# A change to a kernel

A Trainium2 kernel in raw Bass. Each change is traced through the code before it is run; then its result is given, and at the end why.

## The inputs

From the reference program:

~~~python
kernel_name = 'mk_gnn_ffn_d2_gnn_r16_5592f5'
~~~

The reference program's inputs, by name, type and shape:

~~~text
x: float32 [3125, 256]
src: int32 [103125]
dst: int32 [103125]
L0_gnn_W: float32 [4, 64, 256]
L0_gnn_att: float32 [4, 128]
L0_ffn_sW1: float32 [256, 256]
L0_ffn_sb1: float32 [256]
L0_ffn_sW2: float32 [256, 128]
L0_ffn_sb2: float32 [128]
L0_ffn_sW3: float32 [128, 256]
L0_ffn_sb3: float32 [256]
L0_ffn_eW1: float32 [4, 256, 128]
L0_ffn_eb1: float32 [4, 128]
L0_ffn_eW2: float32 [4, 128, 64]
L0_ffn_eb2: float32 [4, 64]
L0_ffn_eW3: float32 [4, 64, 256]
L0_ffn_eb3: float32 [4, 256]
L0_ffn_gW: float32 [256, 4]
L0_ffn_gb: float32 [4]
L1_gnn_W1: float32 [256, 256]
L1_gnn_b1: float32 [256]
L1_gnn_W2: float32 [256, 256]
L1_gnn_b2: float32 [256]
L1_gnn_a: float32 [1]
L1_ffn_attention_mask: float32 [8, 1, 1, 256]
L1_ffn_wr: float32 [256, 1]
L1_ffn_br: float32 [1]
L1_ffn_w1: float32 [256, 1024]
L1_ffn_b1: float32 [1024]
L1_ffn_w2: float32 [1024, 256]
L1_ffn_b2: float32 [256]
~~~

## The kernel

This version passes the check below. Parts that the changes do not touch are left out, as marked.

~~~python
import concourse.bass as bass
from concourse import mybir
from contextlib import ExitStack, contextmanager
import itertools
FP32 = mybir.dt.float32
BF16 = mybir.dt.bfloat16
FP32R = mybir.dt.float32r
I32 = mybir.dt.int32
ALU = mybir.AluOpType
ACT = mybir.ActivationFunctionType
AXX = mybir.AxisListType.X
N = 3125
P = 125
T = N // P
U = 5
F = 256
KF = F // 128
HEADS = 4
DH = F // HEADS
# ... lines 20 to 38 left out
D1 = DH + 1
ZW = DH + 2
Z1 = ZW + 1
W3 = 3 * D1
# ... lines 43 to 75 left out
        def sem(name):
            sems.append(own.enter_context(nc.semaphore(name)))
            return sems[-1]
# ... lines 79 to 146 left out
def edges_and_projection_phase(k):
# ... lines 148 to 152 left out
    with scope(nc, k) as (sb, pb, sem):
        X = k.X
        zs = k.arena[:, :].bitcast(FP32).rearrange("p (t s) -> p t s", t=T)[:, :, 0:HEADS * Z1]
# ... lines 156 to 227 left out
        with nc.Block() as block:
            @block.sync
            def _(sp):
# ... lines 231 to 247 left out
                for i in range(U):
                    sp.wait_ge(z_done, U * (i + 1))
                    for lo_, hi_ in SPLIT:
                        sp.dma_start(k.z_dram[i * U:(i + 1) * U, lo_:hi_].rearrange("t p h c -> p t (h c)"),
                                     zs[lo_:hi_, i * U:(i + 1) * U, :]).then_inc(z_stored, 16)
# ... lines 253 to 259 left out
            def _(pool):
# ... lines 261 to 279 left out
                for gg in range(2 * U):
                    g.tensor_copy(k.iota_rep[:, gg, :, :], k.iota_row[:, :].unsqueeze(2).to_broadcast([128, P, 2]))
# ... lines 282 to 288 left out
            def _(dve):
# ... lines 290 to 304 left out
                v.memset(zs.rearrange("p t (h c) -> p t h c", h=HEADS)[:, :, :, ZW:Z1], 1.0)
# ... lines 306 to 325 left out
                v.tensor_tensor(out=lower[:, :, :], in0=heads[:, :, 0:KSEG],
                                in1=thr[:, :, :].rearrange("p e j -> p (e j)").unsqueeze(2).to_broadcast([P, NB, KSEG]), op=ALU.is_lt)
# ... lines 328 to 358 left out
                v.tensor_tensor(out=more[:, :], in0=more[:, :], in1=span1[:, 0:1].to_broadcast([P, U]), op=ALU.max)
# ... lines 360 to 363 left out
                both = zs.rearrange("p t (h c) -> p t c h", h=HEADS)
# ... lines 365 to 400 left out
            def _(act):
# ... lines 402 to 414 left out
                def transposed(i):
                    for b, tiles in enumerate(BANKS):
# ... lines 417 to 420 left out
                        a.activation(HT[:, i % 2, :, tiles[0] * P:(tiles[0] + n) * P].rearrange("p q (u c) -> p u q c", c=P),
                                     ps_t[:, b, 0:n * KF * P].rearrange("p (u q c) -> p u q c", u=n, c=P), ACT.Copy).then_inc(ht_ready, 1)
                def z_out(i):
                    for t in range(i * U, (i + 1) * U):
                        act.wait_ge(z_ready, t + 1)
                        a.activation(zs.rearrange("p t (h c) -> p t h c", h=HEADS)[:, t, :, 0:ZW],
                                     ps_z[0:P, t % 3, 0:HEADS * ZW].rearrange("p (h c) -> p h c", h=HEADS), ACT.Copy).then_inc(z_done, 1)
                roots(0)
                act.wait_ge(wt_psum, 1)
                a.activation(wT[:, :, :, 2:ZW], ps_w[:, :, :].rearrange("p q (h c) -> p q h c", h=HEADS), ACT.Copy)
                a.activation(wT[:, :, :, 0:2], ps_z[:, 0, 0:WAC].rearrange("p (q j h) -> p q h j", q=KF, j=2), ACT.Copy)
# ... lines 432 to 444 left out
                a.activation(esT[:, :, :].rearrange("r j p -> r (j p)"), ps_t[0:HEADS * T, 0, 0:2 * P], ACT.Copy)
# ... lines 446 to 506 left out
def cut_keys(nc, v, low, win, rel, rq_i, rq_f, rq, lo):
    for j in range(U):
        v.scalar_tensor_tensor(out=rel[:, j, :], in0=low[:, j:j + 1].to_broadcast([P, WIN]), scalar=-float(G * N),
# ... lines 510 to 512 left out
    v.drain()
    v.tensor_copy(rq_f[:, :, :], rq_i[:, :, :])
    v.drain()
    v.scalar_tensor_tensor(out=lo[:, :, :], in0=rq_f[:, :, :], scalar=-float(P), in1=rel[:, :, :], op0=ALU.mult, op1=ALU.add)
    v.tensor_scalar(rq[:, :, :], rq_f[:, :, :], -1.0, float(P), ALU.max, ALU.min)
    v.drain()
def transpose_cuts(t_, k, rq, lo, ps_q, ps_l):
    for j in range(U):
        for c in range(2):
            n = 2 * j + c
            for cut, ps in ((rq, ps_q), (lo, ps_l)):
                last = t_.matmul(ps[:, n // 4, (n % 4) * P:(n % 4 + 1) * P], cut[:, j, c * 128:(c + 1) * 128], k.ident_bf[0:P, 0:P],
                                 start=True, stop=True)
    return last
def cut_pieces(cut, ps):
    for b in range(3):
        n = min(2, U - 2 * b)
        yield (cut[:, 2 * b * T:(2 * b + n) * T, :, :].rearrange("p (j b) g c -> p j c (b g)", j=n),
               ps[:, b, 0:2 * n * P].rearrange("p (j c x) -> p j c x", j=n, c=2))
def copy_cut(v, cut, ps):
    for out, piece in cut_pieces(cut, ps):
        v.tensor_copy(out, piece)
def copy_cut_act(a, cut, ps):
    for out, piece in cut_pieces(cut, ps):
        a.activation(out, piece, ACT.Copy)
HB = [(0, 1, 2), (3, 4)]
PAIR = [0, 1, 2, 0, 1]
BACK = [2, 2, 5, 3, 3]
TQ = 4
NTB = (T + TQ - 1) // TQ
def zparts(k):
    return zrows(k)[:, :, :, :, 0:W3].rearrange("p t h e (c d) -> p t h e c d", c=3)
def zrows(k):
    return k.arena[:, :].rearrange("p (t h e s) -> p t h e s", t=T, h=HEADS, e=2)
def staged_from(n):
    j, rest = divmod(n, U * U)
    block, w = divmod(rest, U)
    row = min(block * QB, N - ST_ROWS)
    col = (j * U + w) * P - (128 - P if w == U - 1 else 0)
    return row, col, block * QB - row, (j * U + w) * P - col, (j * U + w) * P, block * QB
def fetch_transposed(k, sp, n, slot):
    row, col = staged_from(n)[0:2]
    first = k.counts[row, col:col + 128]
    if n >= ST_SLOTS:
        sp.wait_ge(k.st_out[n % ST_SLOTS], 32 * (n // ST_SLOTS))
    sp.dma_start_transpose(slot, bass.AP(first.tensor, first.offset, [[N, ST_ROWS], [1, 128]])).then_inc(k.st_in[n % ST_SLOTS], 16)
def store_transposed(k, sp, n, slot):
    off_row, off_col, d0, s0 = staged_from(n)[2:]
    sp.wait_ge(k.st_in[n % ST_SLOTS], 16 * (n // ST_SLOTS + 1))
    for lo_, hi_ in SPLIT:
        sp.dma_start(k.countsT[d0 + lo_:d0 + hi_, s0:s0 + QB],
                     slot[off_col + lo_:off_col + hi_, off_row:off_row + QB]).then_inc(k.st_out[n % ST_SLOTS], 16)
def staged(n):
    return [len(range(slot, n, ST_SLOTS)) for slot in range(ST_SLOTS)]
def wait_staged(k, sp, n):
    for slot, uses in enumerate(staged(n)):
        if uses:
            sp.wait_ge(k.st_out[slot], 32 * uses)
def count_slot(k, n):
    at = T * QB + 7 + (n % ST_SLOTS) * ST_ROWS
    return k.kinds_all[:, at:at + ST_ROWS]
def count_phase(k):
    nc = k.nc
    v, a, t_ = nc.vector, nc.scalar, nc.tensor
    with scope(nc, k) as (sb, pb, sem):
        hots = U * U * 2 * P * 2
        hot = k.x_mem[:, :, :].rearrange("p t f -> p (t f)").bitcast(BF16)[:, 0:hots].rearrange("p (u g e r c) -> p u g e r c", u=U, g=U, e=2, c=2)
        row_hot, col_hot = hot[:, :, :, 0, :, :], hot[:, :, :, 1, :, :]
        blk = [k.blk, k.kinds_mem[:, 0:T * QB].rearrange("p (t d) -> p t d", t=T)]
        eye_at = T * QB + 7 + ST_SLOTS * ST_ROWS
        minus_eye = k.kinds_mem[:, eye_at:eye_at + P]
        u_dst = sb("u_dst", [P, T, HEADS], FP32)
        m_dst = sb("m_dst", [P, T, HEADS], FP32)
        src_exp = sb("src_exp", [P, T, HEADS, 2], FP32)
        zs = k.arena[:, :].bitcast(FP32).rearrange("p (t s) -> p t s", t=T)[:, :, 0:HEADS * Z1]
        fulls = k.num_mem[:, 0:2 * HEADS * 2 * D1].rearrange("p (a h e d) -> p a h e d", a=2, h=HEADS, e=2)
        HALF_Z = HEADS * D1
        ps = pb("ps_hist", [128, 3, 2, 512], FP32)
        ps_r = pb("ps_rest", [128, 2, 512], FP32)
        hot_done, hist_done, blk_done = sem("hot_done"), sem("hist_done"), sem("blk_done")
# ... lines 593 to 598 stand in the diff
            return fulls[:, bass.ds(t % 2, 1), :, :, :].rearrange("p a h e d -> p (a h) e d")
        def zpart(t, c):
            return zparts(k)[:, bass.ds(t, 1), :, :, c, :].rearrange("p a h e d -> p (a h e) d")
        with nc.Block() as block:
            @block.gpsimd
            def _(pool):
                nc.gpsimd.tensor_scalar(minus_eye, k.ident_bf[0:P, 0:P], -1.0, None, ALU.mult)
                nc.gpsimd.drain().then_inc(eye_set, 1)
                clear_past(k, pool)
            @block.vector
            def _(dve):
                top_b = k.top[:, :].unsqueeze(1).to_broadcast([P, T, HEADS])
                v.tensor_tensor(out=src_exp[:, :, :, 0], in0=k.es[:, :, :], in1=top_b, op=ALU.subtract)
                v.tensor_tensor(out=u_dst[:, :, :], in0=k.ed[:, :, :], in1=top_b, op=ALU.add)
                v.tensor_scalar(k.es_mask[:, :, :], k.es[:, :, :], MASK_SCALE, None, ALU.mult)
                v.drain()
                v.tensor_scalar(src_exp[:, :, :, 1], src_exp[:, :, :, 0], 0.01, None, ALU.mult)
                v.tensor_scalar(k.dst_exp[:, :, :, 1], u_dst[:, :, :], 0.01, None, ALU.mult)
                v.drain()
                v.tensor_tensor(out=m_dst[:, :, :], in0=u_dst[:, :, :], in1=k.dst_exp[:, :, :, 1], op=ALU.max)
                v.drain()
                v.tensor_tensor(out=k.dst_exp[:, :, :, 0], in0=u_dst[:, :, :], in1=m_dst[:, :, :], op=ALU.subtract)
                v.tensor_tensor(out=k.dst_exp[:, :, :, 1], in0=k.dst_exp[:, :, :, 1], in1=m_dst[:, :, :], op=ALU.subtract)
                v.drain().then_inc(terms_done, 1)
                def scale(t):
# ... lines 624 to 633 stand in the diff
                            dve.wait_ge(hist_done, U * (i - 1) + u + 1)
                        if u == 1:
                            if first:
                                dve.wait_ge(exps_done, 1)
                            scale(i)
                        v.tensor_tensor(out=hot[:, u, :, :, :, :].rearrange("q g e r c -> q (g e) r c"), in0=k.iota_rep[:, :, :, :],
                                        in1=k.cutG[:, bass.ds(i * U + u, 1), :, :, :].rearrange("q a g e c -> q (a g e) c").unsqueeze(2)
                                        .to_broadcast([128, 2 * U, P, 2]), op=ALU.is_equal).then_inc(hot_done, 1)
                hots(0, True)
                hots(1, False)
# ... lines 644 to 649 stand in the diff
                    dve.wait_ge(k.mask_done, sum(GROUPS[m]))
                    upper_kinds(k, m)
                    v.drain()
                    lower_kinds(k, m).then_inc(k.kinds_done, GROUPS[m][1])
                v.drain()
            @block.scalar
            def _(act):
                act.sem_inc(blk_done, U)
                act.wait_ge(terms_done, 1)
                a.activation(src_exp[:, :, :, :], src_exp[:, :, :, :], ACT.Exp)
                a.activation(k.dst_exp[:, :, :, :], k.dst_exp[:, :, :, :], ACT.Exp)
                a.drain().then_inc(exps_done, 1)
                def hist_out(j, w, u):
                    act.wait_ge(hist_done, U * (U * j + w) + u + 1)
                    for b, groups in enumerate(HB):
                        n = len(groups) * G
                        last = a.activation(
# ... lines 667 to 675 stand in the diff
                        act.wait_ge(rest_done[c - 1], t + 1)
                        a.activation(zpart(t, c).rearrange("p (b x) d -> p b x d", b=2),
                                     ps_r[0:P, :, 0:HALF_Z].rearrange("p b (x d) -> p b x d", d=D1), ACT.Copy).then_inc(part_done[c], 1)
                def tile(j, w, early=None):
                    i = U * j + w
                    for u in range(U):
                        hist_out(j, w, u)
                        if u == 0:
# ... lines 684 to 693 stand in the diff
                    with act.Fori(1, U if j < U - 1 else U - EARLY) as w:
                        tile(j, w)
                act.wait_ge(k.ed_first, 32)
                act.wait_ge(blk_stored, 32 * U + 32)
                for m in range(EARLY):
                    tile(U - 1, U - EARLY + m, m)
                part(T - 1, 2)
            @block.tensor
            def _(pe):
                def histogram(i, u):
                    pe.wait_ge(hot_done, U * i + u + 1)
                    pe.wait_ge(blk_done, U * i + u + 1 - BACK[u] + U)
                    for b, groups in enumerate(HB):
                        for s, gg in enumerate(groups):
                            for c in range(2):
                                last = t_.matmul(ps[0:P, PAIR[u], b, s * P:(s + 1) * P],
                                                 col_hot[:, u, gg, :, c], row_hot[:, u, gg, :, c],
                                                 start=(c == 0), stop=(c == 1))
                    last.then_inc(hist_done, 1)
                def rest(i, c):
                    if c == 0:
                        pe.wait_ge(scaled, i + 1)
                        if not isinstance(i, int):
                            pe.wait_ge(part_done[2], i)
                    pe.wait_ge(part_done[c], i + 1)
                    for b in range(2):
                        t_.matmul(ps_r[0:P, b, 0:HALF_Z], k.ident[0:P, 0:P],
                                  full(i)[:, 2 * b:2 * b + 2, :, :].rearrange("p h e d -> p (h e d)"), start=True, stop=False)
                        for part in range(c + 1):
                            last = t_.matmul(ps_r[0:P, b, 0:HALF_Z], minus_eye, zpart(i, part)[:, 4 * b:4 * b + 4, :],
                                             start=False, stop=(part == c))
                    last.then_inc(rest_done[c], 1)
                def tile(i):
                    for u in range(U):
                        histogram(i, u)
                        if u == 1 and not isinstance(i, int):
                            rest(i - 1, 1)
                        if u == 3:
                            rest(i, 0)
                pe.wait_ge(eye_set, 1)
                tile(0)
                with pe.Fori(1, T) as i:
                    tile(i)
                rest(T - 1, 1)
            @block.sync
            def _(sp):
                sp.sem_inc(blk_stored, 64)
                for lo_, hi_ in SPLIT:
                    sp.dma_start(k.ed_b[lo_:hi_, :, :],
                                 k.ed_dram[:, (U - 1) * U:T, :].rearrange("h t p -> h (t p)").unsqueeze(0).to_broadcast([hi_ - lo_, HEADS, QB]))\
                        .then_inc(k.ed_first, 16)
                for j in range(U - 1):
                    sp.wait_ge(blk_done, U * U * (j + 1) + U)
                    sp.wait_ge(blk_stored, 32 * j + 64)
                    for lo_, hi_ in SPLIT:
                        sp.dma_start(k.counts[:, j * QB:(j + 1) * QB].rearrange("(t p) d -> p t d", p=P)[lo_:hi_],
                                     blk[j % 2][lo_:hi_, :, :]).then_inc(blk_stored, 16)
                    if j < U - 2:
                        sp.wait_ge(blk_stored, 32 * j + 96)
                    for n in range(ST_EACH * j, min(ST_EACH * (j + 1), ST_COUNT)):
                        fetch_transposed(k, sp, n, count_slot(k, n))
                        if n >= ST_LAG:
                            store_transposed(k, sp, n - ST_LAG, count_slot(k, n - ST_LAG))
                    if j == U - 3:
                        for n in range(ST_COUNT - ST_LAG, ST_COUNT):
                            store_transposed(k, sp, n, count_slot(k, n))
def more_windows_phase(k, r):
    nc = k.nc
    v, t_, g = nc.vector, nc.tensor, nc.gpsimd
    with scope(nc) as (sb, pb, sem):
        low_i = sb("w_low_i", [P, U], I32)
        low = sb("w_low", [P, U], FP32)
        seg_i = sb("w_seg_i", [P, U], I32)
        keys = U * WIN
        win, rel, rq_i, rq_f = (k.kinds_mem[:, c * 2 * keys:(c + 1) * 2 * keys].bitcast(I32 if c == 2 else FP32).rearrange("p (u w) -> p u w", u=U)
                                for c in range(4))
        rq, lo = (k.kinds_mem[:, (8 + c) * keys:(9 + c) * keys].rearrange("p (u w) -> p u w", u=U) for c in range(2))
        ps_q = pb("w_ps_q", [128, 3, 512], FP32)
        ps_l = pb("w_ps_l", [128, 3, 512], FP32)
        consts, seg_ready, cut_ready, cut_psum = sem("w_consts"), sem("w_seg"), sem("w_cut"), sem("w_cut_psum")
# ... lines 774 to 831 left out
def more_counts_phase(k):
    nc = k.nc
    v, t_ = nc.vector, nc.tensor
    with scope(nc) as (sb, pb, sem):
# ... lines 836 to 843 left out
        with nc.Block() as block:
# ... lines 845 to 856 left out
            def _(dve):
                with dve.Fori(0, T) as i:
                    for u in range(U):
                        for cut, hot in ((k.rowG, row_hot), (k.colG, col_hot)):
                            v.tensor_tensor(out=hot[:, :, :, :], in0=k.iota_rep[:, 0:U, :, :],
                                            in1=cut[:, bass.ds(i * U + u, 1), :, :].rearrange("q a g c -> q (a g) c").unsqueeze(2)
                                            .to_broadcast([128, U, P, 2]), op=ALU.is_equal)
# ... lines 864 to 889 left out
def transpose_counts_phase(k, name, counts, countsT, with_max, plane):
    nc = k.nc
    v, t_ = nc.vector, nc.tensor
    with scope(nc) as (sb, pb, sem):
# ... lines 894 to 900 left out
        with nc.Block() as block:
            @block.sync
            def _(sp):
                sp.sem_inc(stored, 16)
                if with_max:
                    for h in range(HEADS):
                        sp.dma_start(es_row[:, h, :].rearrange("q (t p) -> q t p", p=P),
                                     k.es_dram[:, h, :].unsqueeze(0).to_broadcast([P, T, P])).then_inc(es_loaded, 16)
# ... lines 909 to 923 left out
            def _(dve):
                if with_max:
                    dve.wait_ge(es_loaded, 16 * HEADS)
                with dve.Fori(0, T) as i:
# ... lines 928 to 934 left out
                    if with_max:
                        v.tensor_scalar(absent[:, :], tr[:, :], 0.0, -BIG, ALU.is_equal, ALU.mult)
                        v.drain()
                        for h in range(HEADS):
                            v.tensor_tensor_reduce(out=junk[:, :], in0=es_row[:, h, :], in1=absent[:, :], scale=1.0,
# ... lines 940 to 948 left out
def gat_attend_phase(k, name, planes):
# ... lines 950 to 955 left out
    with scope(nc) as (sb, pb, sem):
# ... lines 957 to 963 left out
        zt = k.kinds_mem[:, 2 * R1 * N:2 * (R1 * N + RC * D1)].bitcast(FP32).rearrange("p (r c) -> p r c", r=RC)
        e1 = k.kinds_mem[:, 0:2 * R1 * N].bitcast(FP32).rearrange("p (r n) -> p r n", r=R1)
        e2 = k.X[:, :, :].rearrange("p t f -> p (t f)")[:, 0:R2 * N].rearrange("p (r n) -> p r n", r=R2)
        sums = k.arena[0:D1, 8 * N:10 * N].bitcast(FP32)
# ... lines 968 to 977 left out
        with nc.Block() as block:
            @block.sync
            def _(sp):
# ... lines 981 to 984 left out
                with sp.Fori(0, HEADS) as h:
                    sp.wait_ge(exp_done, 2 * TT * h + 2)
                    for j in range(2):
                        sp.dma_start(row_b[:, bass.ds(h % 2, 1), j, :].rearrange("p a n -> p (a n)"),
                                     k.rows_dram[j, bass.ds(h, 1)].rearrange("a t p -> a (t p)").to_broadcast([P, N])).then_inc(row_in, 16)
                    for t in range(TT):
                        sp.wait_ge(pv_done, TT * h + t + 1 - last_use(t, RC, TT) + TT)
                        sp.dma_start(cnt[:, t % RC, :], planes[t // T][(t % T) * P:(t % T + 1) * P, :]).then_inc(cz_in[t % RC], 16)
                        sp.dma_start(zt[:, t % RC, :], k.z_dram[t % T, :, bass.ds(h, 1), 2:Z1].rearrange("p a c -> p (a c)")).then_inc(cz_in[t % RC], 16)
            @block.vector
            def _(dve):
# ... lines 996 to 1009 left out
                def back(h, r):
                    n = min(7, T - 7 * r)
                    dve.wait_ge(back_psum, NR * h + r + 2)
                    v.tensor_copy(k.acc[:, bass.ds(h, 1), 7 * r:7 * r + n, :].rearrange("p a t c -> p (a t c)"),
                                  ps_t[0:P, 0:n * D1]).then_inc(back_out, 1)
# ... lines 1015 to 1030 left out
            def _(act):
# ... lines 1032 to 1037 left out
                a.activation(rowsT[:, :, :], ps[0:HEADS * T, 0:2, 0:P], ACT.Copy)
                a.drain().then_inc(rowsT_ready, 1)
                def head_sums(h):
                    for c in range(NC):
# ... lines 1042 to 1045 left out
                        a.activation(sums[:, 512 * c:512 * c + n], ps[0:D1, c, 0:n], ACT.Copy).then_inc(head_out, 1)
                def head(h, first):
                    if not first:
                        a.drain()
                    a.activation(es_now[:, 0, :], k.es[:, :, bass.ds(h, 1)].rearrange("p t a -> p (t a)"), ACT.Copy)
                    a.activation(es_now[:, 1, :], k.es[:, :, bass.ds(h, 1)].rearrange("p t a -> p (t a)"), ACT.Copy, scale=0.01)
# ... lines 1052 to 1070 left out
            def _(pe):
# ... lines 1072 to 1075 left out
                def back(h, r):
# ... lines 1077 to 1079 left out
                    for s in range(min(7, T - 7 * r)):
                        t = 7 * r + s
                        last = t_.transpose(ps_t[0:P, s * D1:(s + 1) * D1], sums[:, t * P:(t + 1) * P], k.ident[0:D1, 0:D1])
                    last.then_inc(back_psum, 1)
                def head(h, first):
                    for t in range(TT):
# ... lines 1086 to 1088 left out
                        for c in range(NC):
# ... lines 1090 to 1092 left out
                            last = t_.matmul(ps[0:D1, c, 0:n], zt[:, t % RC, :], e1[:, t % R1, 512 * c:512 * c + n],
# ... lines 1094 to 1102 left out
def gat_finish_phase(k):
    nc = k.nc
    v = nc.vector
    with scope(nc) as (sb, pb, sem):
# ... lines 1107 to 1110 left out
        with nc.Block() as block:
# ... lines 1112 to 1115 left out
            def _(dve):
# ... lines 1117 to 1120 left out
                for h in range(HEADS):
                    v.tensor_tensor(out=k.acc[:, h, :, 0:DH], in0=k.acc[:, h, :, 0:DH],
                                    in1=den[:, h, :].unsqueeze(2).to_broadcast([P, T, DH]), op=ALU.mult)
# ... lines 1124 to 1136 left out
EARLY = 2
# ... lines 1138 to 1143 left out
def mask_tile(k, h, t, slot):
    return k.nc.scalar.activation(kinds_of(k)[:, slot, 0, :], k.ed_b[:, h, :], ACT.Relu, scale=MASK_SCALE, bias=k.es_mask[:, t, h:h + 1])
# ... lines 1146 to 1156 left out
def head_shares(v, k):
    v.tensor_scalar(k.den[:, :, :, :], k.num[:, :, :, DH:D1], 1e-16, None, ALU.max)
# ... lines 1159 to 1161 left out
    v.tensor_tensor(out=k.num[:, :, :, 0:DH], in0=k.num[:, :, :, 0:DH], in1=k.den[:, :, :, :].to_broadcast([P, HEADS, U, DH]), op=ALU.mult)
# ... lines 1163 to 1167 left out
def gat_separable_phase(k):
# ... lines 1169 to 1178 left out
    with scope(nc, k) as (sb, pb, sem):
# ... lines 1180 to 1200 left out
        with nc.Block() as block:
# ... lines 1202 to 1205 left out
            def _(sp):
                sp.sem_inc(group_done, NM - 1)
                sp.sem_inc(bank_free, 2 * U)
                def load_ed(j, h):
                    for lo_, hi_ in SPLIT:
                        sp.dma_start(ed_b[lo_:hi_, h, :],
                                     k.ed_dram[h, bass.ds(j * U, U), :].rearrange("(a t) p -> a (t p)", a=1).to_broadcast([hi_ - lo_, QB]))\
# ... lines 1213 to 1248 left out
            def _(act):
                def scaled(b, h, some):
                    q = HEADS * b + h
                    for u in some:
# ... lines 1253 to 1257 left out
                        a.activation(slope[:, u, :], ps[0:P, BANK[h % 2][u], WP:WP + W3], ACT.Copy,
                                     scale=k.dst_exp[:, bass.ds(U * data(b) + u, 1), h, 1:2].rearrange("p a e -> p (a e)")).then_inc(slope_done, 1)
                def masks(b, h, m, part, first):
                    t0, n = GROUPS[m]
                    if first and h == 0 and m < EARLY:
# ... lines 1263 to 1278 left out
                def block_masks(b, first):
                    for h in range(HEADS):
                        before = None if first and h == 0 else (b, h - 1) if h else (b - 1, HEADS - 1)
                        for m in range(NM):
                            n = GROUPS[m][1]
                            if m == 1 and before:
                                masks(b, h, m, (0, 2), first)
                                scaled(*before, SHARED)
                                masks(b, h, m, (2, n), first)
                                scaled(*before, OWN)
# ... lines 1289 to 1293 left out
                scaled(U - 1, HEADS - 1, ORDER)
            @block.vector
            def _(dve):
                def make_kinds(b, h, m):
                    q = HEADS * b + h
                    t0, n = GROUPS[m]
                    if h == 0 and not isinstance(b, int):
# ... lines 1301 to 1318 left out
                def add_parts(h):
                    v.tensor_tensor(out=num[:, h, :, :], in0=both[:, :, 0:D1], in1=both[:, :, D1:2 * D1], op=ALU.add)
                    v.drain()
                    v.tensor_tensor(out=num[:, h, :, :], in0=num[:, h, :, :], in1=both[:, :, 2 * D1:W3], op=ALU.add)
# ... lines 1323 to 1388 left out
def moe_phase(k):
# ... lines 1390 to 1399 left out
    with scope(nc, k) as (sb, pb, sem):
# ... lines 1401 to 1465 left out
        with nc.Block() as block:
# ... lines 1467 to 1533 left out
            def _(dve):
# ... lines 1535 to 1546 left out
                def bc(s):
                    return s[:, :].unsqueeze(2).to_broadcast([P, U, EX])
# ... lines 1549 to 1668 left out
            def _(act):
# ... lines 1670 to 1674 left out
                def copies(i):
                    for b, tiles in enumerate(BANKS):
                        act.wait_ge(t_ready, 3 * i + b + 1)
                        n = len(tiles)
                        a.activation(HT[:, :, tiles[0] * P:(tiles[0] + n) * P].rearrange("p q (u c) -> p u q c", c=P),
                                     ps_t[:, b, 0:n * KF * P].rearrange("p (u q c) -> p u q c", u=n, c=P), ACT.Copy).then_inc(ht_ready, 1)
                def layers(i, lines):
# ... lines 1682 to 1702 left out
                    a.activation(gT[:, 0:4 * P], ps_t[0:GR, 0, 0:4 * P], ACT.Copy)
                    a.activation(gT[:, 4 * P:QB], ps_t[0:GR, 1, 0:P], ACT.Copy)
# ... lines 1705 to 1714 left out
                def hi_row(i, u):
                    if u == 0:
                        act.wait_ge(top_split, i + 1)
                    a.activation(k.pa[:, bass.ds(i * U + u, 1), F:2 * F].rearrange("p a f -> p (a f)"), top[:, u, :], ACT.Copy)
# ... lines 1719 to 1872 left out
    def __init__(self, sb, sem, name, tiles, take, groups, memory=None):
        self.T, self.take, self.NT = tiles, take, groups
# ... lines 1875 to 1911 left out
def choice_round(dve, v, k, s, r):
    low = 32 - BITS * (r + 1)
    if r:
        v.tensor_tensor(out=s.bits[:, :], in0=k.step[:, r, :], in1=s.now[:, :].to_broadcast([P, NQ - 1]), op=ALU.bitwise_xor)
        v.drain()
    levels = (s.bits[:, :] if r else k.step[:, 0, :]).bitcast(FP32)
    v.tensor_tensor(out=s.ge[:, :, :], in0=s.wcol[:, :].unsqueeze(1).to_broadcast([P, NQ - 1, s.T]),
                    in1=levels.unsqueeze(2).to_broadcast([P, NQ - 1, s.T]), op=ALU.is_ge)
# ... lines 1920 to 1941 left out
def choice_places(dve, v, k, s, pos, ids, memory_free=lambda: None):
# ... lines 1943 to 1963 left out
    v.tensor_tensor(out=s.hot_hi[:, :, :], in0=k.tile_no[:, 0:s.NT].unsqueeze(1).to_broadcast([P, s.T, s.NT]),
                    in1=s.hi[:, :].unsqueeze(2).to_broadcast([P, s.T, s.NT]), op=ALU.is_equal)
    v.drain()
    v.tensor_tensor(out=s.ids2[:, :, 0, :], in0=s.hot_hi[:, :, :], in1=k.tile_no[:, 0:s.T].unsqueeze(2).to_broadcast([P, s.T, s.NT]), op=ALU.mult)
    v.tensor_scalar(s.ids2[:, :, 1, :], s.hot_hi[:, :, :], k.lane_f[:, 0:1], None, ALU.mult)
    lo_pairs = s.lo[:, :].rearrange("p (a c) -> p a c", c=2)
    for a0, a1 in zip(s.parts, s.parts[1:]):
        v.tensor_tensor(out=s.hot_lo[:, a0:a1, :, :], in0=k.iota_pair[:, :, :].unsqueeze(1).to_broadcast([P, a1 - a0, P, 2]),
                        in1=lo_pairs[:, a0:a1, :].unsqueeze(2).to_broadcast([P, a1 - a0, P, 2]), op=ALU.is_equal).then_inc(s.hot_done, 1)
# ... lines 1973 to 1991 left out
        last = t_.matmul(s.ps_ids, s.hot_lo[:, t // 2, :, t % 2], s.ids2[:, t, :, :].rearrange("p e c -> p (e c)"),
                         start=(t == 0), stop=(t == s.T - 1))
    last.then_inc(s.ids_psum, 1)
def convolutions_phase(k, name, counts, countsT, later):
# ... lines 1996 to 2013 left out
    with scope(nc, later) as (sb, pb, sem):
# ... lines 2015 to 2022 left out
        full = sb(name + "full", [P, U, F], FP32)
# ... lines 2024 to 2051 left out
        x_done, root_done, rest_done, rest_stored = (sem(name + "x_done"), sem(name + "root_done"), sem(name + "rest_done"),
                                                     sem(name + "rest_stored"))
        weights_done, x_stored = sem(name + "weights_done"), sem(name + "x_stored")
        with nc.Block() as block:
# ... lines 2056 to 2087 left out
            def _(pool):
                for j in range(2):
                    pool.dma_start(W[:, j, :, :], k.args[f"L1_gnn_W{j + 1}"].rearrange("(q i) o -> i q o", i=128)).then_inc(w_in, 16)
                    pool.dma_start(bias[:, j, :], k.args[f"L1_gnn_b{j + 1}"].unsqueeze(0).to_broadcast([P, F])).then_inc(b_in, 16)
                pool.dma_start(slope[:, :], k.args["L1_gnn_a"].unsqueeze(0).to_broadcast([P, 1])).then_inc(b_in, 16)
                pool.dma_start(k.wr_b[:, :], k.args["L1_ffn_wr"].rearrange("f a -> a f").to_broadcast([P, F])).then_inc(router_in, 16)
                pool.dma_start(k.br_b[:, :], k.args["L1_ffn_br"].unsqueeze(0).to_broadcast([P, 1])).then_inc(router_in, 16)
# ... lines 2095 to 2102 left out
                g.tensor_copy(k.iota_pair[:, :, :], k.iota_row[0:P, :].unsqueeze(2).to_broadcast([P, P, 2]))
# ... lines 2104 to 2109 left out
                for i in range(U - 1):
# ... lines 2111 to 2115 left out
                    if i < U - 2:
                        pool.wait_ge(rest_done, i + 1)
# ... lines 2118 to 2221 left out
            def _(dve):
# ... lines 2223 to 2230 left out
                def split(n, i):
                    v.tensor_scalar(tmp[:, :, :].bitcast(I32), full[:, :, :].bitcast(I32), HI_MASK, None, ALU.bitwise_and)
                    v.drain().then_inc(top_done, 1)
                    v.tensor_tensor(out=ROWS[(n + 1) % 2][:, bass.ds(i * U, U), 0:F], in0=full[:, :, :], in1=tmp[:, :, :],
# ... lines 2235 to 2272 left out
                def means_out(n, i, some=range(U)):
                    q = U * n + i
                    for kk in some:
                        if n == 3 and isinstance(i, int) and i >= U - 2:
# ... lines 2277 to 2292 left out
                        v.scalar_tensor_tensor(out=(k.last_rows if end else full)[:, kk, :], in0=hi, scalar=share, in1=first[:, kk, :],
                                               op0=ALU.mult, op1=ALU.add).then_inc(c_out, 1)
                    v.drain()
                def products_out(n, i):
                    for b, tiles in enumerate(BANKS):
                        dve.wait_ge(z_ready, 3 * (U * (n // 2) + i) + b + 1)
                        for s, u in enumerate(tiles):
                            v.tensor_scalar(full[:, u, :], ps_w[0:P, b, s * F:(s + 1) * F], inv[:, 0, bass.ds(i * U + u, 1)], None, ALU.mult)
# ... lines 2301 to 2308 left out
                def residual(i):
                    out = resid_last if i == U - 1 else resid
                    layernorm(out, i)
                    v.tensor_tensor(out=out[:, :, :], in0=out[:, :, :], in1=bias[:, 1, :].unsqueeze(1).to_broadcast([P, U, F]), op=ALU.add)
                    v.drain()
                def rows_out(n, i, some=range(U)):
                    part = slice(some[0], some[-1] + 1)
                    v.tensor_scalar(tmp[:, part, :], full[:, part, :], 0.0, slope[:, 0:1], ALU.min, ALU.mult)
                    v.drain()
                    v.scalar_tensor_tensor(out=full[:, part, :], in0=full[:, part, :], scalar=0.0, in1=tmp[:, part, :], op0=ALU.max, op1=ALU.add)
                    v.drain()
                    if n == 3:
                        rows = slice(i * U + some[0], i * U + some[-1] + 1)
                        v.tensor_tensor(out=X[:, rows, :], in0=X[:, rows, :], in1=full[:, part, :], op=ALU.add)
# ... lines 2323 to 2336 left out
                layernorm(full, U - 1)
# ... lines 2338 to 2342 left out
                def weights(i):
                    row_dots(v, k, i, full)
                    row_scales(dve, root_done, i + 1, v, k, std, i)
                    v.nop().then_inc(weights_done, 1)
                def rest(i):
# ... lines 2348 to 2350 left out
                    v.nop().then_inc(rest_done, 1)
# ... lines 2352 to 2367 left out
                for i in range(U - 1):
# ... lines 2369 to 2378 left out
                    for some in LAST if i == U - 2 else (range(U),):
# ... lines 2380 to 2383 left out
                        if i >= U - 3:
                            row_dots(v, k, i, full, some)
# ... lines 2386 to 2395 left out
            def _(act):
# ... lines 2397 to 2402 left out
                def hi(n, i):
                    act.wait_ge(top_done, U * (n + 1) + i + 1)
                    a.activation(ROWS[(n + 1) % 2][:, bass.ds(i * U, U), F:2 * F], tmp[:, :, :], ACT.Copy).then_inc(hi_done, 1)
                def widen(n, i, before):
                    q = U * n + i
                    for s in range(NS):
                        for w in range(U):
# ... lines 2410 to 2416 left out
                            if n == 0:
                                a.activation(wide[:, t % RF, :], tile, ACT.Copy,
                                             accum_out=row_sums[:, bass.ds(i, 1), s, w:w + 1].rearrange("p a c -> p (a c)")).then_inc(wide_done, 1)
                            else:
                                a.activation(wide[:, t % RF, :], tile, ACT.Copy).then_inc(wide_done, 1)
# ... lines 2422 to 2435 left out
                for i, root_at in ((U - 2, 4 * U), (U - 1, 3 * U)):
                    for part, some in enumerate(LAST):
                        c0, c1 = some[0] * P, (some[-1] + 1) * P
                        chunk = chunk_of(i, part)
                        for t in range(TB):
# ... lines 2441 to 2446 left out
                            a.activation(wide[:, t % RF, c0:c1], ring[:, (NS * chunk + s) % RB, t % U, c0:c1], ACT.Copy).then_inc(wide_done, 1)
def ffn_phase(k):
# ... lines 2449 to 2458 left out
    last = slice(L * U, T)
# ... lines 2460 to 2466 left out
    with scope(nc) as (sb, pb, sem):
# ... lines 2468 to 2482 left out
        full = k.last_rows
# ... lines 2484 to 2496 left out
        rest_done, rest_stored = sem("f_rest_done"), sem("f_rest_stored")
# ... lines 2498 to 2504 left out
        with nc.Block() as block:
            @block.sync
            def _(sp):
                sp.dma_start(b2[:, :], wr["L1_ffn_b2"].unsqueeze(0).to_broadcast([P, F])).then_inc(b_in, 16)
# ... lines 2509 to 2514 left out
                sp.wait_ge(rest_done, 1)
# ... lines 2516 to 2540 left out
            def _(dve):
# ... lines 2542 to 2600 left out
                v.tensor_scalar(tmp[:, :, :], full, 0.0, k.slope[:, 0:1], ALU.min, ALU.mult)
                v.drain()
                v.tensor_tensor(out=keep[:, :], in0=k.stat[:, 0:SURE_T, 2], in1=keep[:, :], op=ALU.mult)
                v.scalar_tensor_tensor(out=full, in0=full, scalar=0.0, in1=tmp[:, :, :], op0=ALU.max, op1=ALU.add)
                v.drain()
                v.tensor_tensor(out=s.wcol[:, 0:SURE_T], in0=keep[:, :], in1=lowest[:, :], op=ALU.add)
                v.tensor_tensor(out=X[:, last, :], in0=X[:, last, :], in1=full, op=ALU.add)
# ... lines 2608 to 2627 left out
                v.nop().then_inc(rest_done, 1)
# ... lines 2629 to 2634 left out
            def _(act):
                a.activation(warm[:, :], k.eps[:, :], ACT.Gelu_apprx_tanh)
                def copies(g):
                    t0, n = GROUP[g]
                    for b, tiles in enumerate(banks(g)):
                        act.wait_ge(t_ready, sum(BANKN[0:g]) + b + 1)
                        for i, u in enumerate(tiles):
                            m = ROWS[t0 + u]
                            done = a.activation(HT[:, g % 2, :, u * P:u * P + m],
                                                ps_t[:, b, i * KF * P:(i + 1) * KF * P].rearrange("p (q c) -> p q c", c=P)[:, :, 0:m], ACT.Copy)
# ... lines 2645 to 2721 left out
def program(nc, **args):
# ... lines 2723 to 2730 left out
    k.z_dram = dram("z_dram", [T, P, HEADS, Z1], FP32)
# ... lines 2732 to 2740 left out
    with scope(nc) as (sb, pb, sem):
# ... lines 2742 to 2762 left out
        k.num_mem = sb("head_sums", [P, HEADS * U * D1], FP32)
# ... lines 2764 to 2767 left out
        with nc.sbuf_tensor("iota_mem", [128, GROUPS[2][1] * HEADS * WQ], BF16) as k.iota_mem, nc.sbuf_tensor("arena", [P, ARENA], BF16) as k.arena:
# ... lines 2769 to 2772 left out
            with nc.sbuf_tensor("ed_rows", [P, HEADS, QB], FP32) as k.ed_b, nc.sbuf_tensor("blk", [P, T * QB + 1], BF16) as blk_mem, \
# ... lines 2774 to 2777 left out
                with nc.If_cmp(rounds.val, 2, "IS_GE"):
# ... lines 2779 to 2786 left out
                    k.acc = blk_mem[:, :].bitcast(FP32)[:, 0:HEADS * T * D1].rearrange("p (h t c) -> p h t c", h=HEADS, t=T)
# ... lines 2788 to 2850 left out
~~~

## The check

Each version is built for the chip and then run in the instruction-level simulator with its race detector on. The run must end, and the outputs must be finite and agree with the reference within bounds. A version can fail by a data race, a semaphore race, a deadlock, NaN or inf, wrong values, a read of memory that it has not written, or a refusal by the build. The simulator fills memory that was never written with NaN and refuses most reads of bytes that still belong to an earlier tile. The race detector takes semaphore waits and drains, with what follows from them, as order. Queue order serves between TensorE's matmuls and transposes, except in the row-tile case below; on another engine it does not order a compute instruction's write after an earlier compute instruction's read, whatever the distance. It also counts as data races, when nothing orders them, two engines on one PSUM bank and 32-partition quadrant, reads included; two matmuls from different row tiles of one tiling mode into one bank and quadrant; and two Pool instructions in which different Q7 cores both read or both write the same 16 partitions, the cores being counted from each operand's start partition. A wait on an engine's compute instruction covers its earlier compute instructions. Most reads of SBUF or PSUM bytes last written under another tensor's name are refused, padding included.

## Change 1, to the kernel above

~~~diff
--- before.py
+++ after.py
@@ -593,6 +593,7 @@
         blk_stored = k.blk_stored
         terms_done, exps_done = sem("terms_done"), sem("exps_done")
         scaled, eye_set = sem("z_scaled"), sem("minus_eye_set")
+        scaled_low = sem("z_scaled_low")
         part_done = [sem(f"z_part{c}") for c in range(3)]
         rest_done = [sem(f"z_rest{c}") for c in range(2)]
         def full(t):
@@ -624,10 +625,9 @@
                     if not isinstance(t, int):
                         dve.wait_ge(part_done[0], t - 1)
                         dve.wait_ge(rest_done[1], t - 1)
-                    v.tensor_tensor(out=full(t), in0=zs[:, bass.ds(t, 1), :].rearrange("p a (h c) -> p (a h) c", h=HEADS)[:, :, 2:Z1].unsqueeze(2)
-                                    .to_broadcast([P, HEADS, 2, D1]),
-                                    in1=src_exp[:, bass.ds(t, 1), :, :].rearrange("p a h e -> p (a h) e").unsqueeze(3)
-                                    .to_broadcast([P, HEADS, 2, D1]), op=ALU.mult).then_inc(scaled, 1)
+                    v.tensor_tensor(out=full(t)[:, :, 0, :], in0=zs[:, bass.ds(t, 1), :].rearrange("p a (h c) -> p (a h) c", h=HEADS)[:, :, 2:Z1],
+                                    in1=src_exp[:, bass.ds(t, 1), :, 0].rearrange("p a h -> p (a h)").unsqueeze(2)
+                                    .to_broadcast([P, HEADS, D1]), op=ALU.mult).then_inc(scaled, 1)
                 def hots(i, first):
                     for u in range(U):
                         if not first:
@@ -644,6 +644,7 @@
                 with dve.Fori(2, T) as i:
                     hots(i, False)
                 v.drain()
+                dve.wait_ge(scaled_low, T)
                 v.memset(zrows(k)[:, :, 0, :, W3:WP].rearrange("p t e a -> p t (e a)"), 1.0)
                 dve.wait_ge(blk_done, U * T + U)
                 for m in range(MADE):
@@ -667,9 +668,17 @@
                             blk[j % 2][:, :, bass.ds(w * P + u * G * U + groups[0] * G, n)],
                             ps[0:P, PAIR[u], b, 0:n * T].rearrange("p (d t) -> p t d", t=T), ACT.Copy)
                     last.then_inc(blk_done, 1)
+                def scale_low(t):
+                    if not isinstance(t, int) or t > 1:
+                        act.wait_ge(rest_done[1], t - 1)
+                    for h in range(HEADS):
+                        last = a.activation(full(t)[:, h, 1, :], zs[:, bass.ds(t, 1), h * Z1 + 2:(h + 1) * Z1].rearrange("p a c -> p (a c)"),
+                                            ACT.Copy, scale=src_exp[:, bass.ds(t, 1), h, 1])
+                    last.then_inc(scaled_low, 1)
                 def part(t, c):
                     if c == 0:
                         act.wait_ge(scaled, t + 1)
+                        act.wait_ge(scaled_low, t + 1)
                         src = full(t).rearrange("p h e d -> p (h e) d")
                         a.activation(zpart(t, c), src, ACT.Copy).then_inc(part_done[c], 1)
                     else:
@@ -684,10 +693,13 @@
                             part(i, 0)
                         if u == 2 and not (j == 0 and isinstance(w, int)):
                             part(i - 1, 2)
+                        if u == 3 and not (early == EARLY - 1):
+                            scale_low(i + 1)
                         if u == 4:
                             part(i, 1)
                         if early is not None and u < GROUPS[early][1]:
                             mask_tile(k, 0, GROUPS[early][0] + u, slots_of(early)[0] + u).then_inc(k.mask_done, 1)
+                scale_low(0)
                 for j in range(U):
                     act.wait_ge(blk_stored, 32 * (j + 1))
                     tile(j, 0)
~~~

### Trace

1. The diff, hunk by hunk.
 - Hunk 1: adds the semaphore `scaled_low`.
 - Hunk 2: DVE `scale(t)` writes only `full(t)[:, :, 0, :]`, where it used to write both e planes.
 - Hunk 3: adds `dve.wait_ge(scaled_low, T)` before the DVE memset of `zrows(k)[:, :, 0, :, W3:WP]`.
 - Hunk 4: ACT gains `scale_low(t)`, four activations into `full(t)[:, h, 1, :]`. `part(t, 0)` gains a wait on `scaled_low`.
 - Hunk 5: calls `scale_low(i + 1)` at `u == 3`, except in the last early tile, and `scale_low(0)` before the loops.

2. Shapes and operands. D1 = 65, ZW = 66, Z1 = 67.
 - `zs[..., h * Z1 + 2:(h + 1) * Z1]` is 65 wide, and `full(t)[:, h, 1, :]` is [125, 65].
 - The scale `src_exp[:, bass.ds(t, 1), h, 1]` keeps the ds dimension, so it is [P, 1], fp32. An ACTIVATE accepts a per-partition pointer scale, as the Trainium skill's ScalarE page states; `slope` already uses Copy with such a scale.
 - On DVE, out and in0 are [P, 4, 65]. in1 is `src_exp[:, t, :, 0]`, four elements at step 2, merged with a size-1 dimension and broadcast to 65. The shapes agree.
 - All operands are in SBUF and start at partition 0. `fulls` takes 1040 of the 1300 floats of `num_mem`. No space is added.

3. Does every t get its low plane exactly once?
 - `scale_low(0)` comes before the loops. `tile(0, 0)` calls t = 1.
 - For j = 0 the Fori w = 1..4 gives t = 2..5. `tile(1, 0)` has i = 5 and gives t = 6. This continues in the same way.
 - For j = 4, `tile(4, 0)` gives t = 21, and the Fori w = 1, 2 gives 22 and 23. Early m = 0 has i = 23 and gives 24. Early m = 1 has i = 24 and is skipped, since `early == EARLY - 1` with EARLY = 2.
 - That makes t = 0..24, 25 increments, which equals T. The DVE wait for T can be met.

4. Is `full(t)` completely written before it is read?
 - ACT `part(t, 0)` waits for `scaled` ≥ t+1 and `scaled_low` ≥ t+1. Only the fourth activation increments, and a wait on it covers the three before it.
 - PE `rest(i, 0)` waits for `scaled` ≥ i+1 and `part_done[0]` ≥ i+1. The latter comes from ACT's `part(i, 0)`, which itself waited on the low plane. The matmul's read is therefore ordered after both writers.

5. Is a slot overwritten while still in use? Slot t % 2 was last used by t-2.
 - `scale_low(t)` waits for `rest_done[1]` ≥ t-1, so `rest(t-2, 1)`, the last PE reader, is complete, along with the earlier `rest(t-2, 0)`.
 - ACT's own read in `part(t-2, 0)` needs more than queue order. `rest(t-2, 0)` waited for `part_done[0]` ≥ t-1, which is that very read, so the chain through PE covers it. The old `scale_low(t-2)` write lies behind the same chain.
 - With t = 2: the wait is 1, given by `rest(0, 1)`. With t = 6, an int above 1: the wait is 5. With t = 24: the wait is 23. For t = 0 and 1 both slots are fresh.
 - DVE `scale(t)` keeps its waits on `part_done[0]` and `rest_done[1]`.
 - The two planes are disjoint bytes, so DVE and ACT writing one slot at the same time do not touch each other.

6. `zs` and `zparts` share the arena bytes: row t of the fp32 view is row t of the bf16 view. Could a part overwrite z before the low plane has read it?
 - `part(t, 0)` is the first writer of row t. Its new wait `scaled_low` ≥ t+1 puts the read first, and `scaled` does the same for DVE's read. Parts 1 and 2 come later, after `rest_done[0]`, which depends on `part_done[0]`.
 - At `u == 3` of tile i, `scale_low(i + 1)` reads row i+1, while the parts of i and i-1 touch other rows.
 - The closing memset writes ones in head 0 of all rows, bytes that z also holds. It would conflict with ACT's reads, but `dve.wait_ge(scaled_low, T)` stands before it. DVE's own reads are behind its `v.drain()`.

7. Are the bytes that `scale_low(0)` reads ready?
 - `src_exp` was exponentiated by ACT just before, and `a.drain().then_inc(exps_done, 1)` lies between, so the read as a scale sees finished data.
 - `zs` comes from the earlier phase: ACT copies and DVE's memset. ACT has passed `terms_done`, an increment on a DVE drain, and its own drain. Both writers are covered even without counting a block barrier.

8. Can the new wait on ACT lock up?
 - At tile i, `u == 3`, ACT waits for `rest_done[1]` ≥ i, from `rest(i-1, 1)`, which PE issues after `histogram(i, 1)`.
 - ACT has already passed `hist_out` for u = 3, so PE has completed `histogram(i, 3)`, issued after that rest. PE cannot still be waiting before it.
 - `rest(i-1, 1)` itself needs `part(i-1, 1)`, done at `u == 4` of tile i-1.
 - `part(i, 0)` at `u == 0` needs the low plane from tile i-1, `u == 3`, earlier on the same queue.

9. Can DVE's wait for T lock up? It stands after all `hots`.
 - ACT reaches `scale_low(24)` in tile 23. Before it ACT needs `k.ed_first` and `blk_stored` ≥ 192; SP's total is 64 + 4·32 = 192.
 - SP's stores wait on `blk_done` and the staging semaphores, not on DVE's later work. The mask tiles at m = 0 raise `mask_done`, and their visible lines wait for nothing from DVE's tail.
 - DVE next waits for `blk_done` ≥ 130, a point ACT reaches later still. No cycle forms.

10. Semaphores: `scaled_low` has one incrementing engine and two waiters, with monotone counts up to 25. How `scope` clears its semaphores is in left-out lines; the new one is created by the same `sem` helper. Could a threshold be met by the wrong increments? Only ACT raises it, in order, so no.

11. Values: each product is one fp32 multiply of z by the exponential. An ACTIVATE Copy with scale computes in fp32, so the low plane carries the same quantities as before. The bf16 splitting afterwards is unchanged.

12. Weighing. The riskiest new access is ACT's read of `zs` row t, whose bytes `zpart(t, 0)` and the DVE memset overwrite. It is closed by `act.wait_ge(scaled_low, t + 1)` and `dve.wait_ge(scaled_low, T)`. Slot reuse is closed by the wait on `rest_done[1]`. What remains is how the builder takes three register offsets in one activation, which no printed line speaks against. The forecast is that the version passes.

Verdict before the run: it passes the check (chance of passing: 88 in 100).

### Result

The version passed the check. It also gave the right result on a Trainium2 chip.

## Why change 1 passed

A near version failed with a data race:

~~~text
RaceCondition: Single-core race (core 0)
WRITE(arena) without proper synchronization with prior op READ(arena) which is Activation instruction #473, but this WRITE is only synchronized with Activation instructions through #468.
Prior Instruction I-2211 : ACT Activation out=[dt.float32@head_sums_set+195:[[1300, 125], [1, 65]]] in=[dt.float32@arena_set+19269:[[20000, 125], [1, 65]], 0, dt.float32@src_exp_set+195:[[200, 125], [8, 1]], 0] func=ActivationFunctionType.Copy 
Current Instruction I-934 : DVE Memset out=[dt.bfloat16@arena_set+195:[[40000, 125], [1600, 25], [200, 2]]] mode=Const constant=16256 
~~~

From that version to this one:

~~~diff
--- before.py
+++ after.py
@@ -645,4 +645,5 @@
                     hots(i, False)
                 v.drain()
+                dve.wait_ge(scaled_low, T)
                 v.memset(zrows(k)[:, :, 0, :, W3:WP].rearrange("p t e a -> p t (e a)"), 1.0)
                 dve.wait_ge(blk_done, U * T + U)
~~~

Easiest to break: DVE's closing memset of `zrows(k)[:, :, 0, :, W3:WP]`. Those bytes share the arena with `zs`. Before the change DVE read `zs` itself in `scale`, and its own `v.drain()` ordered that read before the memset. The change moves the e = 1 reads to ACT, which a DVE drain does not order. `dve.wait_ge(scaled_low, T)` does.

The near version lacks only that line. Its message decodes to t = 24, h = 1: 19269 = 24·800 + 69, and 69 = 1·67 + 2. The read covers fp32 columns 69 to 133 of the row; the memset covers bf16 columns 195 and 395 of each row, and column 195 lies inside fp32 column 97. DVE's last `hots` trip waits for `hist_done` 120, so `histogram(23, 4)`, which waited for `blk_done` 122, that is 117 of ACT's increments after the initial 5: `hist_out` for u = 1 of tile 23. Before that histogram on PE, `rest(23, 0)` also waited for `part_done[2]` 23, that is ACT's `part(22, 2)` at u = 2 of tile 23, the latest point covered. `scale_low(24)` runs at u = 3 of that tile, later, so nothing ordered it.

With the line, `scaled_low` reaches 25 only when the last activation of `scale_low(24)` is done, and a wait on an engine's compute instruction covers its earlier compute instructions. That rule comes from the check; the line from the code.

The trace in hindsight. The forecast was right. Step 6 decided it: it named the memset over bytes "that z also holds" and the wait standing before it, the very pair in the near version's message. Step 3 supplies the count of 25 that makes the wait both reachable and complete. 

Step 7 rested partly on left-out lines for who writes `zs`, and step 10 on left-out lines for how `scope` clears semaphores; step 9 spoke only of the visible mask lines. Step 12's open doubt, three register offsets in one activation, is settled: the version was built and passed the check, and the chip run gave the right result. The pass also settles steps 8 and 9, since no wait hung.

To carry over. When reads of a buffer move from one engine to another, check every later write to bytes that alias it: a drain on the old engine no longer orders the moved reads, so something that orders the last one must stand before the write, here a wait for a semaphore count covering it.
